# A change to a kernel

A Trainium2 kernel in raw Bass. Each change is traced through the code before it is run; then its result is given, and at the end why.

## The inputs

From the reference program:

~~~python
kernel_name = 'mk_gnn_resnorm_d2_gnn_r32_3a46ba'
~~~

The reference program's inputs, by name, type and shape:

~~~text
x: float32 [50000, 160]
src: int32 [25000]
dst: int32 [25000]
edge_attr_16: float32 [25000, 16]
edge_attr_4: float32 [25000, 4]
edge_attr_64: float32 [25000, 64]
node_vec1: float32 [50000, 1]
L0_gnn_lin1_ws: float32 [64, 64]
L0_gnn_lin1_wv: float32 [32, 32]
L0_gnn_fc_w1: float32 [64, 64]
L0_gnn_fc_w2: float32 [64, 224]
L0_gnn_sc_ws: float32 [64, 96]
L0_gnn_sc_wv: float32 [32, 32]
L0_gnn_lin2_ws: float32 [96, 96]
L0_gnn_lin2_wv: float32 [128, 32]
L1_gnn_Wfc1: float32 [16, 64]
L1_gnn_Wfc2: float32 [64, 192]
L1_gnn_Wsc0: float32 [64, 64]
L1_gnn_Wsc1: float32 [32, 32]
L1_gnn_Wl1_0: float32 [64, 64]
L1_gnn_Wl1_1: float32 [32, 32]
L1_gnn_Wl2_s: float32 [96, 64]
L1_gnn_Wl2_v: float32 [96, 32]
L1_gnn_Wa: float32 [96, 1]
~~~

## The kernel

This version passes the check below. Parts that the changes do not touch are left out, as marked.

~~~python
import math
import numpy as np
import concourse.bass as bass
from concourse import mybir
from contextlib import ExitStack
F32 = mybir.dt.float32
I32 = mybir.dt.int32
ALU = mybir.AluOpType
ACT = mybir.ActivationFunctionType
P = 128
N, E = 50000, 25000
S, V = 64, 32
D = S + 3 * V
M = S + 2 * V
PAIR = 2 * P
NP = -(-E // PAIR)
T = 4
GROUP = T * P
NG = -(-N // GROUP)
N_PAD = NG * GROUP
ROWS = N_PAD + PAIR
H = 64
EPS = 1e-5
WARM = 6
LAYERS = [
    dict(R=64, W=224, SO=96, SG=96, ROW=192, cross=True),
    dict(R=16, W=192, SO=65, SG=64, ROW=162, cross=False),
]
PACK = [("fc1_0", 2 * H), ("fc1_1", 2 * H), ("fc2_0", 224), ("fc2_1", 384),
        ("lin1_m0", M), ("lin1_m1", M), ("lin1_z0", 2 * V), ("lin1_z1", 2 * V),
        ("mapA0", 128), ("mapA1", 97), ("mapB0", 96), ("mapB1", 96), ("mapC", 96),
# ... lines 32 to 36 left out
PACKED = at_
def wait_count(eng, sem, n):
    if not isinstance(n, int) or n > 0:
        eng.wait_ge(sem, n)
def run_stages(eng, base, count, depth, stages, unroll=4):
    assert (count - depth) % unroll == 0
    for k in range(base, base + depth):
        for lag, f in stages:
            if k - lag >= base:
                f(k - lag, k - lag - base, (k - lag) % unroll)
    with eng.Fori(base + depth, base + count - unroll + 1, unroll) as i:
        for r in range(unroll):
            for lag, f in stages:
                f(i + (r - lag), i + (r - lag - base), (base + depth + r - lag) % unroll)
    for k in range(base + count, base + count + depth):
        for lag, f in stages:
            if k - lag < base + count:
                f(k - lag, k - lag - base, (k - lag) % unroll)
def first_of(u, ring):
    return NG + (u - NG) % ring
def landed(j, turn, ring, per=16):
    return (j - turn) * (per // ring) + per
def stored(n, turn, per=16):
    return per * len(range(turn, n, 4))
RING = 8
SHARED = 7
def shared(m):
    return isinstance(m, int) and m >= NG - SHARED
def program(nc, A, out):
    ctx = ExitStack()
    with ctx:
        def sb(name, shape, dt=F32):
            return ctx.enter_context(nc.sbuf_tensor(name, shape, dt))
        def two(name, shape, dt=F32):
            return [sb(f"{name}{u}", shape, dt) for u in range(2)] * (RING // 2)
        def four(name, shape, dt=F32):
            return [sb(f"{name}{u}", shape, dt) for u in range(4)] * (RING // 4)
        def eight(name, shape, dt=F32):
            return [sb(f"{name}{u}", shape, dt) for u in range(RING)]
        def sem(name):
            return ctx.enter_context(nc.semaphore(name))
        def sem4(name):
            return [sem(f"{name}{u}") for u in range(4)] * (RING // 4)
        def dram(name, shape):
            return nc.dram_tensor(name, shape, F32, kind="Internal").ap()
        x1_rows = dram("x1_rows", (N_PAD, D))
        base_rows = dram("base_rows", (N_PAD, D))
        table = [dram(f"table{l}", (ROWS, LAYERS[l]["ROW"])) for l in range(2)]
        ident = sb("ident", [P, P])
        weights = sb("weights", [P, PACKED])
        def packed(name, rows=P):
            return weights[0:rows, PLACE[name]]
# ... lines 89 to 97 left out
        zeros = sb("zeros", [P, 16 * 192])
        earlier = sb("earlier", [P, PAIR])
# ... lines 100 to 107 left out
        to_spare = sb("to_spare", [P, NP * 2])
        a_all = sb("a_all", [P, NG, T])
        half_a = sb("half_a", [P, NG, T])
        src_all = sb("src_all", [P, NP * 2], I32)
        xg = [sb(f"xg{u}", [P, 2, D + 1]) for u in range(RING)]
        attrT = eight("attrT", [P, P])
        dst_row = four("dst_row", [P, PAIR], I32)
        xgT = two("xgT", [P, 3, P])
        xz = two("xz", [P, 2, V])
        hidT = two("hidT", [P, P])
        hs = two("hs", [P, 2, D + 2 * V])
        mid = two("mid", [P, 2, 352])
        midT = two("midT", [P, 6, P])
# ... lines 121 to 146 left out
        both = sb("both", [P, 2 * T, 2])
        minus_and_two = sb("minus_and_two", [P, 2, 2 * T])
        norm2 = [sb(f"norm{h}", [P, 2, 2 * T]) for h in range(RING // 2)]
        shift = [norm2[u // 2][:, 0, u % 2 * T:(u % 2 + 1) * T] for u in range(RING)]
        rstd = [norm2[u // 2][:, 1, u % 2 * T:(u % 2 + 1) * T] for u in range(RING)]
        y = four("y", [P, T, D])
        small2 = [sb(f"small{h}", [P, 4, 2, T]) for h in range(RING // 2)]
        W1 = LAYERS[1]["ROW"]
        tab1_2 = [w[:, :, 0:T * W1].rearrange("p g (t c) -> p g t c", c=W1) for w in tab2]
        tab1 = [tab1_2[u // 2][:, u % 2, :, :] for u in range(RING)]
        ps = ctx.enter_context(nc.psum_tensor("ps", [P, 8 * 512], F32))
        def bank(b, n=512):
            return ps[:, b * 512:b * 512 + n]
        xgT_ps = bank(0, 384).rearrange("p (k e) -> p k e", k=3)
# ... lines 161 to 167 left out
        def rows_of(b, n):
            return ps[:, b * 512:(b + 2) * 512].rearrange("p (t c) -> p t c", t=T)[:, :, 0:n]
# ... lines 170 to 175 left out
        s_w = sem("weights_loaded")
        s_all = sem("edge_arrays_loaded")
        s_fill = sem("weights_cleared")
        s_scaled = sem("weights_scaled")
        s_pconst = sem("pool_constants_made")
        s_step = sem("constants_step")
        s_zero = [sem(f"table{l}_zeroed") for l in range(2)]
        s_src = sem("src_loaded")
        s_attr = [sem(f"attr_loaded{u}") for u in range(RING)]
        s_attr0 = sem("attr_cleared")
        s_drow = sem4("dst_row_loaded")
        s_gather = [sem(f"rows_gathered{u}") for u in range(RING)]
        s_scat = sem4("sums_scattered")
        s_sptick = sem("sp_waited")
        s_atick = sem("act_waited")
        s_dtick = sem("dve_waited")
        s_xz = sem("z_gathered_together")
# ... lines 193 to 214 left out
        s_same = sem("same_dst_ready")
# ... lines 216 to 264 left out
        for l in range(2):
            SG = LAYERS[l]["SG"]
# ... lines 267 to 269 left out
        def planes(ap):
            return ap.rearrange("p t (i c) -> p t i c", c=V)
        block = ctx.enter_context(nc.Block())
        @block.sync
        def _(sp):
            sp.dma_start(src_all[:, :], A["src_col"]).then_inc(s_src, 16)
            sp.dma_start(weights[:, :], A["weights"]).then_inc(s_w, 16)
            sp.dma_start(dst_all[:, :], A["dst_col"]).then_inc(s_all, 16)
            sp.dma_start(attr_all[:, :, :].rearrange("p a b -> p (a b)"), A["attr6"]).then_inc(s_all, 16)
            sp.dma_start(a_all[:, :, :].rearrange("p g t -> p (g t)"), A["a_node"]).then_inc(s_all, 16)
            for l in range(2):
                base = l * NP
                def load_attr(j, m, u, early=False):
                    if l == 0 and isinstance(m, int) and 4 <= m < RING and not early:
                        return
                    wait_count(sp, s_hid, j - 7)
                    R2 = 2 * LAYERS[l]["R"]
                    sp.dma_start(attrT[u][0:R2, :], A[f"attrT{l}"][bass.ds(m, 1)].rearrange("a k e -> k (a e)")).then_inc(s_attr[u], 16)
                def load_dst_row(j, m, u):
                    wait_count(sp, s_same, j - 3)
                    sp.dma_start(dst_row[u][:, :], A["dst_row"][bass.ds(m, 1), :].partition_broadcast(P)).then_inc(s_drow[u], 16)
                def clear_table0(j, m, u):
                    if isinstance(m, int) and m == 3:
                        for k in range(4, RING):
                            load_attr(k, k, k, early=True)
                        sp.wait_ge(s_fill, 1)
                        W0 = LAYERS[0]["ROW"]
                        for k in range(25):
                            n = min(2048, ROWS - k * 2048)
                            sp.dma_start(table[0][k * 2048:k * 2048 + n, :].rearrange("(p r) c -> p (r c)", p=P),
                                         zeros[:, 0:n // P * W0]).then_inc(s_zero[0], 16)
                def clear_table1(j, m, u):
                    if not (isinstance(m, int) and m >= NP - 8):
                        sp.wait_ge(s_scat[u % 4], landed(j, u % 4, 4, 32))
                    sp.dma_start(table[1][bass.ds(m * GROUP, GROUP), :].rearrange("(p t) c -> p (t c)", t=T),
                                 zeros[:, 0:T * LAYERS[1]["ROW"]]).then_inc(s_zero[1], 16)
                def load_x1(g, m, u):
                    v = u % 4
                    wait_count(sp, s_bstore[v], landed(g - 4, first_of(v, 4), 4))
                    sp.sem_inc(s_sptick, 1)
                    sp.dma_start(x1g[v][:, :, :].rearrange("p t c -> p (t c)"),
                                 x1_rows[bass.ds(m * GROUP, GROUP), :].rearrange("(p t) c -> p (t c)", t=T)).then_inc(s_x1[v], 32)
                def store_base(g, m, u):
                    v = u % 4
                    sp.wait_ge(s_z1, 2 * (g + 1 - NG))
                    sp.dma_start(base_rows[bass.ds(m * GROUP, GROUP), :].rearrange("(p t) c -> p (t c)", t=T),
                                 x1g[v][:, :, :].rearrange("p t c -> p (t c)")).then_inc(s_bstore[v], 16)
                assert NP == NG
                if l == 1:
                    sp.wait_ge(s_attr0, 1)
                    for u in range(4):
                        sp.wait_ge(s_store[u], stored(NG, u))
                run_stages(sp, base, NP, 10, [(0, load_attr), (0, load_dst_row)] +
                           ([(0, clear_table0), (8, clear_table1)] if l == 0 else [(4, store_base), (0, load_x1)]), RING)
                W = LAYERS[l]["ROW"]
                def load_turned(g, m, u):
                    wait_count(sp, s_xb, g - 7)
                    sp.dma_start(xzT[u][:, :], A["xzT"][bass.ds(m, 1)].rearrange("a k n -> k (a n)")).then_inc(s_nxT[u], 16)
                def load_base(g, m, u):
                    wait_count(sp, s_res, g - 7)
                    sp.sem_inc(s_sptick, 1)
                    sp.dma_start(x1g[u][:, :, :].rearrange("p t c -> p (t c)"),
                                 base_rows[bass.ds(m * GROUP, GROUP), :].rearrange("(p t) c -> p (t c)", t=T)).then_inc(s_base[u], 16)
                def load_table(g, m, u):
                    if isinstance(m, int) and m == 0:
                        for v in range(4):
                            sp.wait_ge(s_scat[v], stored((l + 1) * NP, v, 32))
                    if l == 0:
                        wait_count(sp, s_f, g - 7)
                        sp.sem_inc(s_sptick, 1)
                    wait_count(sp, s_res if l else s_fhalf, g - 7)
                    sp.sem_inc(s_sptick, 1)
                    sp.dma_start(tab2[u // 2][:, u % 2, 0:T * W],
                                 table[l][bass.ds(m * GROUP, GROUP), :].rearrange("(p t) c -> p (t c)", t=T)).then_inc(s_nx[u], 16)
                def store_last():
                    to = x1_rows if l == 0 else out
                    for m in range(NG - SHARED, NG):
                        u = (l * NG + m) % RING
                        sp.wait_ge(s_y, l * NG + m + 1)
                        sp.wait_ge(s_yrest, SHARED * l + m - (NG - SHARED) + 1)
                        sp.dma_start(to[m * GROUP:(m + 1) * GROUP, :].rearrange("(p t) c -> p (t c)", t=T),
                                     y[u][:, :, :].rearrange("p t c -> p (t c)")).then_inc(s_store[u], 16)
                if l == 0:
                    run_stages(sp, 0, NG, 10, [(0, load_turned), (1, load_table)], RING)
                    store_last()
                    sp.dma_start(table[1][N_PAD:ROWS, :].rearrange("(p t) c -> p (t c)", p=P),
                                 zeros[:, 0:2 * LAYERS[1]["ROW"]]).then_inc(s_zero[1], 16)
                else:
                    for u in range(4):
                        sp.wait_ge(s_bstore[u], landed(2 * NG - 4 + (u - 2 * NG) % 4, first_of(u, 4), 4))
                    run_stages(sp, NG, NG, 10, [(0, load_base), (2, load_table)], RING)
                    store_last()
            for u in range(4):
                sp.wait_ge(s_store[u], stored(2 * NG, u))
        @block.gpsimd
        def _(pool):
# ... lines 366 to 368 left out
            nc.gpsimd.memset(minus_and_two[:, :, :], 2.0)
            nc.gpsimd.iota(spare_i[:, :, :], pattern=[[0, NP], [P, 2]], base=N_PAD, channel_multiplier=1).then_inc(s_step, 1)
            pool.wait_ge(s_step, 1)
            nc.gpsimd.affine_select(out=ident[:, :], in_=ident[:, :], compare_op=ALU.not_equal, fill=1.0,
                                    base=0, pattern=[[-1, P]], channel_multiplier=1)
# ... lines 374 to 376 left out
            for l in range(2):
                rows, width = (A["x_rows"], D + 1) if l == 0 else (x1_rows, D)
                def gather(j):
                    wait_count(pool, s_xgT, j - RING + 1)
                    if l == 0:
                        wait_count(pool, s_ea, j - RING + 1)
                    for t in range(2):
                        at = (j - l * NP) * 2 + t
                        pool.indirect_dma_start(
                            out=xg[j % RING][:, t, 0:width], out_offset=None, in_=rows,
                            in_offset=bass.IndirectOffsetOnAxis(ap=src_all[:, at:at + 1], axis=0)).then_inc(s_gather[j % RING], 16)
                def scatter(j):
                    pool.wait_ge(s_sumsb, j + 1)
                    if l == 0:
                        pool.wait_ge(s_row, j + 1)
                    if j > 0:
                        pool.wait_ge(s_scat[(j - 1) % 4], landed(j - 1, (j - 1) % 4, 4, 32))
                    if j == l * NP:
                        pool.wait_ge(s_zero[l], 16 * (25 if l == 0 else NG + 1))
                    W = LAYERS[l]["ROW"]
                    for t in range(2):
                        at = (j - l * NP) * 2 + t
                        pool.indirect_dma_start(
                            out=table[l], out_offset=bass.IndirectOffsetOnAxis(ap=row_all[:, at:at + 1], axis=0),
                            in_=sums[j % 4][:, t, 0:W], in_offset=None, compute_op=ALU.add).then_inc(s_scat[j % 4], 16)
                if l == 0:
                    pool.wait_ge(s_src, 16)
                else:
                    for u in range(4):
                        pool.wait_ge(s_store[u], stored(NG, u))
                for k in range(l * NP, (l + 1) * NP + RING):
                    if k < (l + 1) * NP:
                        gather(k)
                    if k - RING >= l * NP:
                        scatter(k - RING)
                def powers(g, m, u):
                    if u % 2 == 0:
                        return
                    h = u // 2
                    st = stats2[h][:, :, :, :].rearrange("p g t s -> p (g t) s")
                    tt, ts = nc.gpsimd.tensor_tensor, nc.gpsimd.tensor_scalar
                    pool.wait_ge(s_bn, g + 1)
                    tt(apart[:, :], st[:, :, 1], st[:, :, 4], ALU.subtract)
                    tt(both[:, :, :], st[:, :, 1:3], st[:, :, 4:6], ALU.add).then_inc(s_p1, 2)
                    pool.wait_ge(s_p1, g + 1)
                    tt(apart2[:, :], apart[:, :], apart[:, :], ALU.mult)
                    ts(var_in[:, :], both[:, :, 1], 4.0 / D, 4.0 * EPS, ALU.mult, ALU.add).then_inc(s_p2, 2)
                    ts(minus_and_two[:, 0, :], both[:, :, 0], -1.0, None, ALU.mult)
                    pool.wait_ge(s_p2, g + 1)
                    tt(var4[:, :], var_in[:, :], apart2[:, :], ALU.add).then_inc(s_p3, 2)
                    pool.wait_ge(s_p3, g + 1)
                    tt(half_rstd[:, :], var4[:, :], minus_half[:, :], ALU.pow).then_inc(s_rstd, 2)
                    pool.wait_ge(s_rstd, g + 1)
                    tt(norm2[h][:, :, :], minus_and_two[:, :, :], half_rstd[:, :].unsqueeze(1).to_broadcast([P, 2, 2 * T]),
                       ALU.mult).then_inc(s_shift, 2)
                def factor(g, m, u):
                    if u % 2 == 0:
                        return
                    tt = nc.gpsimd.tensor_tensor
                    h = u // 2
                    q = small2[h]
                    pool.wait_ge(s_q2, g + 1 - NG)
                    tt(q[:, 1, :, :], a_all[:, bass.ds(m - 1, 2), :], q[:, 1, :, :], ALU.mult).then_inc(s_q3, 2)
                    pool.wait_ge(s_q3, g + 1 - NG)
                    tt(q[:, 2, :, :], q[:, 1, :, :], tab1_2[h][:, :, :, 0], ALU.mult).then_inc(s_q4, 2)
                    pool.wait_ge(s_q4, g + 1 - NG)
                    tt(q[:, 3, :, :], q[:, 2, :, :], q[:, 1, :, :], ALU.mult).then_inc(s_q5, 2)
                def tanh_argument(g, m, u):
                    wait_count(pool, s_fhalf, g - 3)
                    pool.sem_inc(s_ptick, 1)
                    pool.wait_ge(s_added, g + 1)
                    pool.sem_inc(s_ptick, 1)
                    half = half_a[:, bass.ds(m, 1), :].rearrange("p g t -> p (g t)").unsqueeze(2).to_broadcast([P, T, V])
                    nc.gpsimd.tensor_tensor(gate[u][:, :, :], tab[u][:, :, S:96], half, ALU.mult).then_inc(s_arg, 1)
                def gated_half(g, m, u):
                    pool.wait_ge(s_scgate, g + 1)
                    pool.sem_inc(s_ptick, 1)
                    wait_count(pool, s_y, g - 7)
                    b = slice(T // 2, T)
                    nc.gpsimd.tensor_tensor(planes(res[u][:, b, S:D]), planes(tab[u][:, b, 96:192]),
                                            gate[u][:, b, :].unsqueeze(2).to_broadcast([P, T // 2, 3, V]), ALU.mult).then_inc(s_fhalf, 1)
# ... lines 458 to 460 left out
                    run_stages(pool, NG, NG, 10, [(0, factor), (5, powers)], RING)
        @block.tensor
        def _(pe):
            mm, turn = nc.tensor.matmul, nc.tensor.transpose
            pe.wait_ge(s_scaled, 1)
            pe.wait_ge(s_pconst, 1)
            for l in range(2):
                L = LAYERS[l]
                SO, R2 = L["SO"], 2 * L["R"]
                def turn_x(j, m, u):
                    pe.wait_ge(s_gather[u], landed(j, u, RING, 32))
                    pe.wait_ge(s_xz, j + 1)
                    wait_count(pe, s_xgTsb, j)
                    for t in range(2):
                        turn(xgT_ps[:, t, :], xg[u][:, t, 0:M], ident[:, :])
                    turn(xgT_ps[0:2 * V, 2, :], xz[u][:, :, :], ident[:, :]).then_inc(s_xgT, 1)
                def hidden(j, m, u):
                    pe.wait_ge(s_attr[u], landed(j, u, RING))
                    wait_count(pe, s_hidsb, j)
                    mm(hidT_ps, fc1[l][:, :], attrT[u][:, :], start=True, stop=True).then_inc(s_hid, 1)
                def first_map(j, m, u):
                    pe.wait_ge(s_xgTsb, j + 1)
                    wait_count(pe, s_hs, j)
                    pe.wait_ge(s_hidsb, j + 1)
                    for t in range(2):
                        mm(h_ps[:, t, 0:M], xgT[u][:, t, :], lin1_m[l][:, :], start=True, stop=True)
                    mm(h_ps[:, :, M:D], xgT[u][:, 2, :], lin1_z[l][:, :], start=True, stop=True).then_inc(s_h, 1)
                def edge_weights(j, m, u):
                    wait_count(pe, s_mid, j)
                    if l == 0:
                        for t in range(2):
                            q = slice(t * H, (t + 1) * H)
                            last = mm(w_ps[0][:, t, :], hidT[u][q, :], fc2[0][q, :], start=True, stop=True)
                    else:
                        last = mm(w_ps[1].rearrange("p t c -> p (t c)"), hidT[u][:, :], fc2[1][:, :], start=True, stop=True)
                    last.then_inc(s_wd, 1)
                def turn_mid(j, m, u):
                    pe.wait_ge(s_mid, j + 1)
                    wait_count(pe, s_midTsb, j)
                    for c in range(2):
                        for t in range(2):
                            last = turn(midT_ps[:, 2 * c + t, :], mid[u][:, t, c * P:(c + 1) * P], ident[:, :])
                    if L["cross"]:
                        for t in range(2):
                            last = turn(midT_ps[0:96, 4 + t, :], mid[u][:, t, 256:352], ident[:, :])
                    last.then_inc(s_midT, 1)
# ... lines 507 to 518 left out
                    last.then_inc(s_o, 1)
                def sum_pair(j, m, u):
                    pe.wait_ge(s_ms, j + 1)
                    pe.wait_ge(s_mv, j + 1)
                    pe.wait_ge(s_same, j + 1)
                    wait_count(pe, s_sumsb, j)
                    mm(sum_ps[l][:, 0, :], same0[u][:, :], msg[l][u][:, 0, :], start=True, stop=False)
                    mm(sum_ps[l][:, 0, :], same1[u][:, 0:P], msg[l][u][:, 1, :], start=False, stop=True)
                    mm(sum_ps[l][:, 1, :], same1[u][:, P:PAIR], msg[l][u][:, 1, :], start=True, stop=True).then_inc(s_sum, 1)
                def turn1(g, b, u):
                    v = u % 4
                    pe.wait_ge(s_x1[v], landed(g, first_of(v, 4), 4, 32))
                    pe.wait_ge(s_x1z, g + 1 - NG)
                    wait_count(pe, s_nTsb, 2 * (g - NG) + b)
                    for t in range(2):
                        last = turn(x1T_ps[:, t * P:(t + 1) * P], x1g[v][:, 2 * b + t, 0:M], ident[:, :])
                    if b == 0:
                        last = turn(z1T_ps, x1z[v][:, :, :], ident[:, :])
                    last.then_inc(s_nT, 1)
                def nodes1(g, b, u):
                    v = u % 4
                    pe.wait_ge(s_nTsb, 2 * (g - NG) + b + 1)
                    wait_count(pe, s_z1, 2 * (g - NG) + b)
                    for t in range(2):
                        q = slice((2 * b + t) * P, (2 * b + t + 1) * P)
                        mm(n1_ps[:, t, 0:M], xT[v][:, q], self_m[1][:, :], start=True, stop=True)
                    mm(n1_ps[:, :, M:D], z1T[v][:, :], self_z[1][:, b * 2 * V:(b + 1) * 2 * V], start=True, stop=True).then_inc(s_n1, 1)
                def turn1a(g, m, u):
                    turn1(g, 0, u)
                def turn1b(g, m, u):
                    turn1(g, 1, u)
                def nodes1a(g, m, u):
                    nodes1(g, 0, u)
                def nodes1b(g, m, u):
                    nodes1(g, 1, u)
# ... lines 554 to 565 left out
                def nodes0(g, m, u):
                    pe.wait_ge(s_nxT[u], landed(g, u, RING))
                    wait_count(pe, s_added, g - 1)
                    o = n0_ps[u]
                    for t in range(T):
                        mm(o[:, t, 0:160], xT[u][:, t * P:(t + 1) * P], self_m[0][:, :], start=True, stop=True)
                    for b in range(2):
                        last = mm(o[:, 2 * b:2 * b + 2, 160:192], zT[u][:, :], self_z[0][:, b * 2 * V:(b + 1) * 2 * V],
                                  start=True, stop=True)
                    last.then_inc(s_np, 1)
                def turn_back(g, m, u):
                    wait_count(pe, s_res, g - 1)
                    for t in range(T):
                        turn(x0_ps[u][:, t, 0:M], xT[u][:, t * P:(t + 1) * P], ident[:, :])
                    for b in range(2):
                        q = slice(b * 2 * V, (b + 1) * 2 * V)
                        last = turn(x0_ps[u][:, 2 * b:2 * b + 2, M:D], zT[u][q, :], ident[q, q])
                    last.then_inc(s_xb, 1)
                if l == 0:
                    pe.wait_ge(s_sumsb, NP)
                    for _ in range(WARM):
                        mm(ps[:, 0:512], ident[:, :], zeros[:, 0:512], start=True, stop=True)
                    run_stages(pe, 0, NG, 10, [(0, nodes0), (3, turn_back)], RING)
        @block.scalar
        def _(act):
            copy = nc.scalar.copy
            for l in range(2):
                L = LAYERS[l]
                SO, W = L["SO"], L["ROW"]
                def copy_h(j, m, u):
                    act.wait_ge(s_h, j + 1)
                    if not (isinstance(j, int) and j == (l + 1) * NP - 1):
                        act.wait_ge(s_hid, j + 2)
                    wait_count(act, s_mid, j - 1)
                    copy(hs[u][:, :, 0:D], h_ps[:, :, :])
                    copy(hs[u][:, :, D:D + 2 * V], h_ps[:, :, S:S + 2 * V]).then_inc(s_hs, 1)
                def hidden_act(j, m, u):
                    act.wait_ge(s_hid, j + 1)
                    wait_count(act, s_wd, j - 1)
                    nc.scalar.activation(hidT[u][:, :], hidT_ps, ACT.Silu).then_inc(s_hidsb, 1)
                def copy_z(j, m, u):
                    act.wait_ge(s_gather[u], landed(j, u, RING, 32))
                    wait_count(act, s_xgT, j - 1)
                    copy(xz[u][:, :, :], xg[u][:, :, M:D]).then_inc(s_xz, 1)
                def copy_xT(j, m, u):
                    act.wait_ge(s_xgT, j + 1)
                    wait_count(act, s_h, j - 1)
                    copy(xgT[u][:, 0:2, :], xgT_ps[:, 0:2, :])
                    copy(xgT[u][0:2 * V, 2, :], xgT_ps[0:2 * V, 2, :]).then_inc(s_xgTsb, 1)
                def copy_message(j, m, u):
                    act.wait_ge(s_o, j + 1)
                    wait_count(act, s_sum, j - 1)
                    copy(msg[l][u][:, :, 0:SO], o_ps[l][:, :, 0:SO]).then_inc(s_ms, 1)
                def copy_midT(j, m, u):
                    act.wait_ge(s_midT, j + 1)
                    wait_count(act, s_o, j - 1)
                    last = copy(midT[u][:, 0:4, :], midT_ps[:, 0:4, :])
                    if L["cross"]:
                        last = copy(midT[u][0:96, 4:6, :], midT_ps[0:96, 4:6, :])
                    last.then_inc(s_midTsb, 1)
                def copy_sums(j, m, u):
                    act.wait_ge(s_sum, j + 1)
                    wait_count(act, s_scat[u % 4], landed(j - 4, u % 4, 4, 32))
                    copy(sums[u][:, :, 0:W], sum_ps[l][:, :, :]).then_inc(s_sumsb, 1)
                def copy_z1(g, m, u):
                    v = u % 4
                    act.wait_ge(s_x1[v], landed(g, first_of(v, 4), 4, 32))
                    wait_count(act, s_nT, 2 * (g - 1 - NG))
                    copy(x1z[v][:, :, :], x1g[v][:, :, M:D]).then_inc(s_x1z, 1)
                def copy_nT(g, b, u):
                    v = u % 4
                    act.wait_ge(s_nT, 2 * (g - NG) + b + 1)
                    wait_count(act, s_n1, 2 * (g - NG - 3) + b)
                    last = copy(xT[v][:, 2 * b * P:2 * (b + 1) * P], x1T_ps)
                    if b == 0:
                        last = copy(z1T[v][:, :], z1T_ps)
                    last.then_inc(s_nTsb, 1)
                def copy_nTa(g, m, u):
                    copy_nT(g, 0, u)
                def copy_nTb(g, m, u):
                    copy_nT(g, 1, u)
# ... lines 647 to 653 left out
                def gates(g, m, u):
                    act.wait_ge(s_added, g + 1)
                    wait_count(act, s_y, g - 7)
                    for t in range(T):
                        a = a_all[:, bass.ds(m, 1), t:t + 1].rearrange("p g t -> p (g t)")
                        last = nc.scalar.activation(res[u][:, t, 0:S], tab[u][:, t, 0:S], ACT.Silu, scale=a)
                    last.then_inc(s_silu, 1)
                    act.wait_ge(s_arg, g + 1)
                    nc.scalar.activation(gate[u][:, :, :], gate[u][:, :, :], ACT.Tanh).then_inc(s_gate, 1)
                def normalise(g, m, u):
                    act.wait_ge(s_shift, g + 1)
                    wait_count(act, s_store[u], landed(g - 4, u % 4, 4))
                    for t in range(T // 2 if shared(m) else T):
                        last = nc.scalar.activation(y[u][:, t, :], res[u][:, t, :], ACT.Identity,
                                                    scale=rstd[u][:, t:t + 1], bias=shift[u][:, t:t + 1])
                    last.then_inc(s_y, 1)
                def store(g, m, u):
                    if shared(m):
                        return
                    act.wait_ge(s_y, g + 1)
                    act.sem_inc(s_atick, 1)
                    to = x1_rows if l == 0 else out
                    act.dma_start(to[bass.ds(m * GROUP, GROUP), :].rearrange("(p t) c -> p (t c)", t=T),
                                  y[u][:, :, :].rearrange("p t c -> p (t c)")).then_inc(s_store[u], 16)
                run_stages(act, l * NG, NG, 10 if l else 18, ([(8, normalise), (9, store), (0, gates)] if l == 0 else [(9, store), (8, normalise)]), RING)
        @block.vector
        def _(dve):
            tt, stt = nc.vector.tensor_tensor, nc.vector.scalar_tensor_tensor
            nc.vector.memset(zeros[:, :], 0.0).then_inc(s_fill, 1)
            for u in range(2):
                nc.vector.memset(xgT[u][:, :, :], 0.0)
# ... lines 685 to 690 left out
            dve.wait_ge(s_pconst, 1)
            nc.vector.tensor_scalar(half_a[:, :, :], a_all[:, :, :], 0.5, None, ALU.mult).then_inc(s_half, 1)
            nc.vector.tensor_copy(dst_f[:, :], dst_all[:, :]).then_inc(s_dstf, 1)
            dve.wait_ge(s_dstf, 1)
            tt(to_spare[:, :], spare_row[:, :, :].rearrange("p j t -> p (j t)"), dst_f[:, :], ALU.subtract).then_inc(s_tsp, 1)
            dve.wait_ge(s_tsp, 1)
            for l in range(2):
                L = LAYERS[l]
                SO = L["SO"]
                def scale_attr(j, m, u):
                    dve.wait_ge(s_gather[u], landed(j, u, RING, 32))
                    at = bass.ds(m * 2, 2)
                    a = xg[u][:, :, D:D + 1].to_broadcast([P, 2, 6])
                    tt(ea_all[:, at, :], attr_all[:, at, :], a, ALU.mult).then_inc(s_ea, 1)
                def products(j, m, u):
# ... lines 706 to 711 left out
                    def comp(k):
                        return ea_all[:, bass.ds(m * 2, 2), k:k + 3].unsqueeze(3).to_broadcast([P, 2, 3, V])
                    def e0(t):
                        return ea_all[:, bass.ds(m * 2 + t, 1), 0:1].rearrange("p a b -> p (a b)")
# ... lines 716 to 726 left out
                    dve.wait_ge(s_dot1, j + 1)
                    tt(dot[u][:, :, :], dot[u][:, :, :], prod[u][:, :, 2 * V:3 * V], ALU.add).then_inc(s_dot2, 1)
                    if L["cross"]:
                        tt(crossA[u][:, :, :], crossA[u][:, :, :], crossB[u][:, :, :], ALU.subtract).then_inc(s_cross, 1)
# ... lines 731 to 740 left out
                def message_vectors(j, m, u):
                    dve.wait_ge(s_ms, j + 1)
                    wait_count(dve, s_sum, j - 1)
                    e1 = ea_all[:, bass.ds(m * 2, 2), 1:4].unsqueeze(3).to_broadcast([P, 2, 3, V])
                    p32 = o_ps[l][:, :, SO + 3 * V:SO + 4 * V].unsqueeze(2).to_broadcast([P, 2, 3, V])
                    tt(planes(pe1[u][:, :, :]), p32, e1, ALU.mult).then_inc(s_pe1, 1)
                def message_sum(j, m, u):
                    dve.wait_ge(s_pe1, j + 1)
                    tt(msg[l][u][:, :, SO:SO + 3 * V], pe1[u][:, :, :], o_ps[l][:, :, SO:SO + 3 * V], ALU.add).then_inc(s_mv, 1)
                def compare(j, m, u):
                    dve.wait_ge(s_drow[u], landed(j, u % 4, 4))
                    wait_count(dve, s_sum, j - 3)
                    def dst(t):
                        return dst_f[:, bass.ds(m * 2 + t, 1)]
                    nc.vector.tensor_scalar(same0[u][:, :], dst_row[u][:, 0:P], dst(0), None, ALU.is_equal)
                    nc.vector.tensor_scalar(same1[u][:, :], dst_row[u][:, :], dst(1), None, ALU.is_equal).then_inc(s_same, 1)
                def mark_later(j, m, u):
                    dve.wait_ge(s_same, j + 1)
                    dve.sem_inc(s_dtick, 1)
                    ttr = nc.vector.tensor_tensor_reduce
                    ttr(out=junk[:, 0:P], in0=same0[u][:, :], in1=earlier[:, P:PAIR], scale=1.0, scalar=0.0,
                        op0=ALU.mult, op1=ALU.max, accum_out=is_later[u][:, 0:1])
                    ttr(out=junk[:, P:], in0=same1[u][:, :], in1=earlier[:, :], scale=1.0, scalar=0.0,
                        op0=ALU.mult, op1=ALU.max, accum_out=is_later[u][:, 1:2]).then_inc(s_later, 1)
                def step_rows(j, m, u):
                    dve.wait_ge(s_later, j + 1)
                    tt(step[u][:, :], is_later[u][:, :], to_spare[:, bass.ds(m * 2, 2)], ALU.mult).then_inc(s_stepd, 1)
                def choose_rows(j, m, u):
                    dve.wait_ge(s_stepd, j + 1)
                    at = bass.ds(m * 2, 2)
                    tt(row_all[:, at], step[u][:, :], dst_f[:, at], ALU.add).then_inc(s_row, 1)
                def add_self(g, m, b, u):
                    v = u % 4
                    dve.wait_ge(s_n1, 2 * (g - NG) + b + 1)
                    for t in range(2):
                        a = a_all[:, bass.ds(m, 1), 2 * b + t:2 * b + t + 1].rearrange("p g t -> p (g t)")
                        last = stt(x1g[v][:, 2 * b + t, :], n1_ps[:, t, :], a, x1g[v][:, 2 * b + t, :], ALU.mult, ALU.add)
                    last.then_inc(s_z1, 1)
                def add_self_a(g, m, u):
                    add_self(g, m, 0, u)
                def add_self_b(g, m, u):
                    add_self(g, m, 1, u)
# ... lines 783 to 794 left out
                def add_table(g, m, u):
                    dve.wait_ge(s_np, g + 1)
                    dve.wait_ge(s_nx[u], landed(g, u, RING))
                    tt(tab[u][:, :, :], n0_ps[u], tab[u][:, :, :], ALU.add).then_inc(s_added, 1)
                def scale_gates(g, m, u):
                    dve.wait_ge(s_gate, g + 1)
                    half = half_a[:, bass.ds(m, 1), :].rearrange("p g t -> p (g t)").unsqueeze(2).to_broadcast([P, T, V])
                    stt(gate[u][:, :, :], gate[u][:, :, :], 1.0, half, ALU.add, ALU.mult).then_inc(s_scgate, 1)
                def gated0(g, m, u):
                    dve.wait_ge(s_scgate, g + 1)
                    wait_count(dve, s_y, g - 7)
                    a = slice(0, T // 2)
                    tt(planes(res[u][:, a, S:D]), planes(tab[u][:, a, 96:192]),
                       gate[u][:, a, :].unsqueeze(2).to_broadcast([P, T // 2, 3, V]), ALU.mult).then_inc(s_f, 1)
                def residual0(g, m, u):
                    dve.wait_ge(s_f, g + 1)
                    dve.sem_inc(s_dtick, 1)
                    dve.wait_ge(s_fhalf, g + 1)
                    dve.sem_inc(s_dtick, 1)
                    dve.wait_ge(s_xb, g + 1)
                    dve.wait_ge(s_silu, g + 1)
                    tt(res[u][:, :, :], res[u][:, :, :], x0_ps[u], ALU.add).then_inc(s_res, 1)
                def normalise_rest(g, m, u):
                    if shared(m):
                        dve.wait_ge(s_shift, g + 1)
                        dve.wait_ge(s_store[u], landed(g - 4, u % 4, 4))
                        for t in range(T // 2, T):
                            last = nc.vector.tensor_scalar(y[u][:, t, :], res[u][:, t, :], rstd[u][:, t:t + 1], shift[u][:, t:t + 1],
                                                           ALU.mult, ALU.add)
                        last.then_inc(s_yrest, 1)
                def mean_factor(g, m, u):
                    if u % 2 == 0:
                        return
                    h = u // 2
                    q = small2[h]
                    for v in (u - 1, u):
                        dve.wait_ge(s_nx[v], landed(g + v - u, v, RING))
                    nc.vector.tensor_scalar(q[:, 0, :, :], tab1_2[h][:, :, :, 161], 1.0, None, ALU.max).then_inc(s_q1, 2)
                    dve.wait_ge(s_q1, g + 1 - NG)
                    nc.vector.reciprocal(q[:, 1, :, :], q[:, 0, :, :]).then_inc(s_q2, 2)
                def table_row1(g, m, u):
                    dve.wait_ge(s_base[u], landed(g, first_of(u, RING), RING))
                    dve.wait_ge(s_q5, g + 1 - NG)
                    wait_count(dve, s_y, g - 7)
                    for t in range(T):
                        last = stt(res[u][:, t, :], tab1[u][:, t, 1:161], small2[u // 2][:, 3, u % 2, t:t + 1], x1g[u][:, t, :],
                                   ALU.mult, ALU.add)
                    last.then_inc(s_res, 1)
                def stats_of(g, m, u):
                    dve.wait_ge(s_res, g + 1)
                    wait_count(dve, s_shift, g - 6 - u % 2)
                    for t in range(T):
                        last = nc.vector.bn_stats(stats[u][:, t, :], res[u][:, t, :])
                    last.then_inc(s_bn, 1)
# ... lines 849 to 852 left out
def weights_of(g):
    w = np.zeros((P, PACKED), np.float32)
    def put(name, row, col, block):
        at = PLACE[name].start + col
        w[row:row + block.shape[0], at:at + block.shape[1]] = block
    for l, (w1, w2, l1s, l1v, scs, scv) in enumerate([
            ("L0_gnn_fc_w1", "L0_gnn_fc_w2", "L0_gnn_lin1_ws", "L0_gnn_lin1_wv", "L0_gnn_sc_ws", "L0_gnn_sc_wv"),
            ("L1_gnn_Wfc1", "L1_gnn_Wfc2", "L1_gnn_Wl1_0", "L1_gnn_Wl1_1", "L1_gnn_Wsc0", "L1_gnn_Wsc1")]):
        R, SG, SO = LAYERS[l]["R"], LAYERS[l]["SG"], LAYERS[l]["SO"]
# ... lines 862 to 882 left out
def kernel(**inputs):
# ... lines 884 to 893 left out
    def edges(v, fill=0):
        p = np.full((NP * PAIR,) + v.shape[1:], fill, v.dtype)
        p[:E] = v
        return p.reshape((NP, 2, P) + v.shape[1:])
# ... lines 898 to 913 left out
    aps = {k[3:]: nc.dram_tensor(k, v.shape, mybir.dt.from_np(v.dtype), kind="ExternalInput").ap()
           for k, v in arrays.items()}
    out = nc.dram_tensor("out_rows", (N_PAD, D), F32, kind="ExternalOutput").ap()
# ... lines 917 to 921 left out
~~~

## The check

Each version is built for the chip and then run in the instruction-level simulator with its race detector on. The run must end, and the outputs must be finite and agree with the reference within bounds. A version can fail by a data race, a semaphore race, a deadlock, NaN or inf, wrong values, a read of memory that it has not written, or a refusal by the build. The simulator fills memory that was never written with NaN and refuses most reads of bytes that still belong to an earlier tile.

## Change 1, to the kernel above

~~~diff
--- before.py
+++ after.py
@@ -22,6 +22,12 @@
 H = 64
 EPS = 1e-5
 WARM = 6
+CHUNK = 2048
+SHIFT = 11
+NCLEAR = -(-ROWS // CHUNK)
+FLY = 4
+BOUND = 16
+EARLY = 15
 LAYERS = [
     dict(R=64, W=224, SO=96, SG=96, ROW=192, cross=True),
     dict(R=16, W=192, SO=65, SG=64, ROW=162, cross=False),
@@ -111,7 +117,6 @@
         src_all = sb("src_all", [P, NP * 2], I32)
         xg = [sb(f"xg{u}", [P, 2, D + 1]) for u in range(RING)]
         attrT = eight("attrT", [P, P])
-        dst_row = four("dst_row", [P, PAIR], I32)
         xgT = two("xgT", [P, 3, P])
         xz = two("xz", [P, 2, V])
         hidT = two("hidT", [P, P])
@@ -150,6 +155,13 @@
         shift = [norm2[u // 2][:, 0, u % 2 * T:(u % 2 + 1) * T] for u in range(RING)]
         rstd = [norm2[u // 2][:, 1, u % 2 * T:(u % 2 + 1) * T] for u in range(RING)]
         y = four("y", [P, T, D])
+        drow4 = [sb(f"dst_row{u}", [P, PAIR], I32) for u in range(4)]
+        dst_row = drow4 + [w.rearrange("p t d -> p (t d)")[:, 0:PAIR].bitcast(I32) for w in y[0:4]]
+        dst_pair = sb("dst_pair", [NP, PAIR], I32)
+        last_dst = sb("last_dst", [NP, 1])
+        last_row = sb("last_row", [1, NP], I32)
+        chunk_of = sb("chunk_of", [1, NP], I32)
+        cleared_need = sb("cleared_need", [1, NP], I32)
         small2 = [sb(f"small{h}", [P, 4, 2, T]) for h in range(RING // 2)]
         W1 = LAYERS[1]["ROW"]
         tab1_2 = [w[:, :, 0:T * W1].rearrange("p g (t c) -> p g t c", c=W1) for w in tab2]
@@ -179,11 +191,19 @@
         s_scaled = sem("weights_scaled")
         s_pconst = sem("pool_constants_made")
         s_step = sem("constants_step")
-        s_zero = [sem(f"table{l}_zeroed") for l in range(2)]
+        s_zero0 = [sem(f"table0_zeroed{u}") for u in range(4)]
+        s_zero1 = sem("table1_zeroed")
+        s_cleared = sem("table0_chunks_cleared")
+        s_pairs = sem("dst_by_pairs_loaded")
+        s_last = sem("last_dst_of_pairs")
+        s_lastT = sem("last_dst_turned")
+        s_need1 = sem("last_dst_as_integer")
+        s_need2 = sem("chunk_of_last_dst")
+        s_need = sem("chunks_needed")
         s_src = sem("src_loaded")
         s_attr = [sem(f"attr_loaded{u}") for u in range(RING)]
         s_attr0 = sem("attr_cleared")
-        s_drow = sem4("dst_row_loaded")
+        s_drow = [sem(f"dst_row_loaded{u}") for u in range(RING)]
         s_gather = [sem(f"rows_gathered{u}") for u in range(RING)]
         s_scat = sem4("sums_scattered")
         s_sptick = sem("sp_waited")
@@ -274,35 +294,46 @@
         def _(sp):
             sp.dma_start(src_all[:, :], A["src_col"]).then_inc(s_src, 16)
             sp.dma_start(weights[:, :], A["weights"]).then_inc(s_w, 16)
+            sp.dma_start(dst_pair[:, :], A["dst_row"]).then_inc(s_pairs, 16)
             sp.dma_start(dst_all[:, :], A["dst_col"]).then_inc(s_all, 16)
             sp.dma_start(attr_all[:, :, :].rearrange("p a b -> p (a b)"), A["attr6"]).then_inc(s_all, 16)
             sp.dma_start(a_all[:, :, :].rearrange("p g t -> p (g t)"), A["a_node"]).then_inc(s_all, 16)
             for l in range(2):
                 base = l * NP
                 def load_attr(j, m, u, early=False):
-                    if l == 0 and isinstance(m, int) and 4 <= m < RING and not early:
+                    if l == 0 and isinstance(m, int) and m < EARLY and not early:
                         return
                     wait_count(sp, s_hid, j - 7)
                     R2 = 2 * LAYERS[l]["R"]
                     sp.dma_start(attrT[u][0:R2, :], A[f"attrT{l}"][bass.ds(m, 1)].rearrange("a k e -> k (a e)")).then_inc(s_attr[u], 16)
-                def load_dst_row(j, m, u):
-                    wait_count(sp, s_same, j - 3)
+                def load_dst_row(j, m, u, early=False):
+                    if l == 0 and isinstance(m, int) and m < EARLY and not early:
+                        return
+                    wait_count(sp, s_same, j - 7)
                     sp.dma_start(dst_row[u][:, :], A["dst_row"][bass.ds(m, 1), :].partition_broadcast(P)).then_inc(s_drow[u], 16)
-                def clear_table0(j, m, u):
-                    if isinstance(m, int) and m == 3:
-                        for k in range(4, RING):
-                            load_attr(k, k, k, early=True)
-                        sp.wait_ge(s_fill, 1)
-                        W0 = LAYERS[0]["ROW"]
-                        for k in range(25):
-                            n = min(2048, ROWS - k * 2048)
-                            sp.dma_start(table[0][k * 2048:k * 2048 + n, :].rearrange("(p r) c -> p (r c)", p=P),
-                                         zeros[:, 0:n // P * W0]).then_inc(s_zero[0], 16)
+                def clear_chunk(k):
+                    n = min(CHUNK, ROWS - k * CHUNK)
+                    sp.dma_start(table[0][k * CHUNK:k * CHUNK + n, :].rearrange("(p r) c -> p (r c)", p=P),
+                                 zeros[:, 0:n // P * LAYERS[0]["ROW"]]).then_inc(s_zero0[k % 4], 16)
+                def clear_table0():
+                    sp.wait_ge(s_fill, 1)
+                    for k in range(NCLEAR):
+                        if k >= FLY:
+                            sp.wait_ge(s_zero0[(k - FLY) % 4], 16 * ((k - FLY) // 4 + 1))
+                            sp.sem_inc(s_cleared, 1)
+                        clear_chunk(k)
+                        if k >= 4 and k % 2 == 0 and 8 + (k - 4) // 2 < EARLY:
+                            j = 8 + (k - 4) // 2
+                            load_attr(j, j, j % RING, early=True)
+                            load_dst_row(j, j, j % RING, early=True)
+                    for k in range(NCLEAR - FLY, NCLEAR):
+                        sp.wait_ge(s_zero0[k % 4], 16 * (k // 4 + 1))
+                        sp.sem_inc(s_cleared, 1)
                 def clear_table1(j, m, u):
                     if not (isinstance(m, int) and m >= NP - 8):
                         sp.wait_ge(s_scat[u % 4], landed(j, u % 4, 4, 32))
                     sp.dma_start(table[1][bass.ds(m * GROUP, GROUP), :].rearrange("(p t) c -> p (t c)", t=T),
-                                 zeros[:, 0:T * LAYERS[1]["ROW"]]).then_inc(s_zero[1], 16)
+                                 zeros[:, 0:T * LAYERS[1]["ROW"]]).then_inc(s_zero1, 16)
                 def load_x1(g, m, u):
                     v = u % 4
                     wait_count(sp, s_bstore[v], landed(g - 4, first_of(v, 4), 4))
@@ -315,12 +346,14 @@
                     sp.dma_start(base_rows[bass.ds(m * GROUP, GROUP), :].rearrange("(p t) c -> p (t c)", t=T),
                                  x1g[v][:, :, :].rearrange("p t c -> p (t c)")).then_inc(s_bstore[v], 16)
                 assert NP == NG
-                if l == 1:
+                if l == 0:
+                    clear_table0()
+                else:
                     sp.wait_ge(s_attr0, 1)
                     for u in range(4):
                         sp.wait_ge(s_store[u], stored(NG, u))
-                run_stages(sp, base, NP, 10, [(0, load_attr), (0, load_dst_row)] +
-                           ([(0, clear_table0), (8, clear_table1)] if l == 0 else [(4, store_base), (0, load_x1)]), RING)
+                run_stages(sp, base, NP, 18 if l == 0 else 10, [(0, load_attr), (0, load_dst_row)] +
+                           ([(8, clear_table1)] if l == 0 else [(4, store_base), (0, load_x1)]), RING)
                 W = LAYERS[l]["ROW"]
                 def load_turned(g, m, u):
                     wait_count(sp, s_xb, g - 7)
@@ -353,7 +386,7 @@
                     run_stages(sp, 0, NG, 10, [(0, load_turned), (1, load_table)], RING)
                     store_last()
                     sp.dma_start(table[1][N_PAD:ROWS, :].rearrange("(p t) c -> p (t c)", p=P),
-                                 zeros[:, 0:2 * LAYERS[1]["ROW"]]).then_inc(s_zero[1], 16)
+                                 zeros[:, 0:2 * LAYERS[1]["ROW"]]).then_inc(s_zero1, 16)
                 else:
                     for u in range(4):
                         sp.wait_ge(s_bstore[u], landed(2 * NG - 4 + (u - 2 * NG) % 4, first_of(u, 4), 4))
@@ -391,8 +424,12 @@
                         pool.wait_ge(s_row, j + 1)
                     if j > 0:
                         pool.wait_ge(s_scat[(j - 1) % 4], landed(j - 1, (j - 1) % 4, 4, 32))
-                    if j == l * NP:
-                        pool.wait_ge(s_zero[l], 16 * (25 if l == 0 else NG + 1))
+                    if l == 0 and j < BOUND:
+                        pool.wait_ge(s_cleared, need[j])
+                    if l == 0 and j == BOUND:
+                        pool.wait_ge(s_cleared, NCLEAR)
+                    if j == NP:
+                        pool.wait_ge(s_zero1, 16 * (NG + 1))
                     W = LAYERS[l]["ROW"]
                     for t in range(2):
                         at = (j - l * NP) * 2 + t
@@ -404,7 +441,11 @@
                 else:
                     for u in range(4):
                         pool.wait_ge(s_store[u], stored(NG, u))
+                need = []
                 for k in range(l * NP, (l + 1) * NP + RING):
+                    if k == RING:
+                        pool.wait_ge(s_need, 1)
+                        need = [pool.value_load(cleared_need[0:1, j:j + 1], min_val=1, max_val=NCLEAR) for j in range(BOUND)]
                     if k < (l + 1) * NP:
                         gather(k)
                     if k - RING >= l * NP:
@@ -464,6 +505,8 @@
             mm, turn = nc.tensor.matmul, nc.tensor.transpose
             pe.wait_ge(s_scaled, 1)
             pe.wait_ge(s_pconst, 1)
+            pe.wait_ge(s_last, 1)
+            turn(bank(7)[0:1, 0:NP], last_dst[:, :], ident[0:NP, 0:NP]).then_inc(s_lastT, 1)
             for l in range(2):
                 L = LAYERS[l]
                 SO, R2 = L["SO"], 2 * L["R"]
@@ -522,6 +565,8 @@
                     pe.wait_ge(s_mv, j + 1)
                     pe.wait_ge(s_same, j + 1)
                     wait_count(pe, s_sumsb, j)
+                    if isinstance(j, int) and j == 0:
+                        pe.wait_ge(s_need1, 1)
                     mm(sum_ps[l][:, 0, :], same0[u][:, :], msg[l][u][:, 0, :], start=True, stop=False)
                     mm(sum_ps[l][:, 0, :], same1[u][:, 0:P], msg[l][u][:, 1, :], start=False, stop=True)
                     mm(sum_ps[l][:, 1, :], same1[u][:, P:PAIR], msg[l][u][:, 1, :], start=True, stop=True).then_inc(s_sum, 1)
@@ -589,6 +634,10 @@
         @block.scalar
         def _(act):
             copy = nc.scalar.copy
+            for u in range(RING):
+                act.dma_start(attrT[u][0:2 * LAYERS[0]["R"], :],
+                              A["attrT0"][u:u + 1].rearrange("a k e -> k (a e)")).then_inc(s_attr[u], 16)
+                act.dma_start(dst_row[u][:, :], A["dst_row"][u:u + 1, :].partition_broadcast(P)).then_inc(s_drow[u], 16)
             for l in range(2):
                 L = LAYERS[l]
                 SO, W = L["SO"], L["ROW"]
@@ -694,6 +743,14 @@
             dve.wait_ge(s_dstf, 1)
             tt(to_spare[:, :], spare_row[:, :, :].rearrange("p j t -> p (j t)"), dst_f[:, :], ALU.subtract).then_inc(s_tsp, 1)
             dve.wait_ge(s_tsp, 1)
+            dve.wait_ge(s_pairs, 16)
+            nc.vector.tensor_reduce(last_dst[:, :], dst_pair[:, :], mybir.AxisListType.X, ALU.max).then_inc(s_last, 1)
+            dve.wait_ge(s_lastT, 1)
+            nc.vector.tensor_copy(last_row[:, :], bank(7)[0:1, 0:NP]).then_inc(s_need1, 1)
+            dve.wait_ge(s_need1, 1)
+            nc.vector.tensor_scalar(chunk_of[:, :], last_row[:, :], SHIFT, None, ALU.arith_shift_right).then_inc(s_need2, 1)
+            dve.wait_ge(s_need2, 1)
+            nc.vector.tensor_scalar(cleared_need[:, :], chunk_of[:, :], 1, None, ALU.add).then_inc(s_need, 1)
             for l in range(2):
                 L = LAYERS[l]
                 SO = L["SO"]
@@ -748,7 +805,7 @@
                     dve.wait_ge(s_pe1, j + 1)
                     tt(msg[l][u][:, :, SO:SO + 3 * V], pe1[u][:, :, :], o_ps[l][:, :, SO:SO + 3 * V], ALU.add).then_inc(s_mv, 1)
                 def compare(j, m, u):
-                    dve.wait_ge(s_drow[u], landed(j, u % 4, 4))
+                    dve.wait_ge(s_drow[u], landed(j, u, RING))
                     wait_count(dve, s_sum, j - 3)
                     def dst(t):
                         return dst_f[:, bass.ds(m * 2 + t, 1)]
~~~

### Trace

1. The hunks in order.
 - Constants: CHUNK, SHIFT, NCLEAR, FLY, BOUND, EARLY.
 - `dst_row` becomes eight entries, of which 4 to 7 are int32 views of `y[0..3]`. New `dst_pair`, `last_dst`, `last_row`, `chunk_of`, `cleared_need`.
 - Semaphores: `s_zero0[4]`, `s_zero1`, `s_cleared`, the `s_last`/`s_need` chain, and `s_drow` eight wide.
 - SP: loads `dst_pair`. Table 0 is cleared up front, four clears in flight, with edge loads 8 to 14 mixed in. Depth is 18 for layer 0.
 - Pool: `scatter` waits on `s_cleared` by `need[j]` for j < 16 and by NCLEAR at 16. `value_load` runs at k == 8.
 - PE: a turn of `last_dst` into bank 7, and a wait on `s_need1` before `sum_pair(0)`.
 - ACT: issues loads 0 to 7 of `attrT` and `dst_row`.
 - DVE: reduce, copy, shift, add. `compare` waits with RING.

2. Constants. NP = ceil(25000/256) = 98 and NG = ceil(50000/512) = 98. N_PAD = 50176 and ROWS = 50432. NCLEAR = ceil(50432/2048) = 25. The last chunk is 24, rows 49152 to 50431, n = 1280, 10 rows per partition. 98 - 18 = 80 and 98 - 10 = 88 both divide by 8, so the assert holds. `zeros` has 16*192 columns, and 2048/128*192 fits exactly.

3. Is any edge load missing or doubled? ACT issues 0 to 7. In `clear_table0`, k = 4, 6, ..., 16 gives j = 8, ..., 14, and k = 18 gives 15, which `< EARLY` excludes. The stages skip integer m < 15; the prologue reaches m = 17, so 15, 16 and 17 are loaded there. The Fori starts at 18. Each load occurs once.

4. Ring of eight for `dst_row`. Load j overwrites j-8 and waits `s_same` >= j-7. `landed(j, u, RING)` at j = 98, u = 2 is 96*2+16 = 208 = 13 loads, namely 2, 10, ..., 98. Load 8 is issued after `s_same` >= 1, so after `compare(0)` met its own wait; no two loads in flight share an `s_drow`. The same holds for `s_attr`, through `s_hid` >= j-7.

5. Does the alias with `y` collide? Each `y` has 4*160 = 640 words, and the view takes 256. In layer 0 `normalise(0)` waits `s_shift` >= 1, which follows `s_bn` from DVE, after all `compare` calls; `mark_later` waits `s_same` on that queue. In layer 1 SP waits `s_store[u]` >= `stored(NG, u)` for all four before any load. The alias is ordered both ways.

6. The bound's arithmetic. `dst_pair` is [98, 256] int32, reduced along the free axis into fp32; values stay below 2^24, so they are exact. The turn has input [98, 1], identity [98, 98], output [1, 98] in PSUM. It follows `s_pconst` and `s_last`. DVE copies it to int32, shifts by 11 and adds 1, each step waiting on the one before. Pool loads 16 values after `s_need` >= 1. Who else uses bank 7? `sum_pair(0)` waits `s_need1`; the bank assignments are left out.

7. Is `s_cleared` a true prefix count? At k, SP waits `s_zero0[(k-4)%4]` >= 16*((k-4)//4+1), then increments. Clear k on that semaphore is issued only afterwards. At k = 4 the wait is 16, at k = 24 it is slot 0 >= 96, the sixth clear there. The tail covers 21 to 24; slot 0 reaches 112. So `s_cleared` = c means chunks 0 to c-1 have landed. No semaphore race.

8. Can SP's mixed-in waits deadlock? At k = 4 SP needs `s_hid` and `s_same` >= 1, with `s_cleared` = 1. At k = 16 it needs 7 and 7, with `s_cleared` = 13. `compare(6)` needs `s_sum` >= 3, and later gathers sit behind `scatter(0)` and its `need[0]`. With dst in ascending order a pair spans about 512 nodes, so `need[0]` is 1 and `need[6]` about 2; the chain moves. Whether the host sorts is in left-out lines of `kernel`; the change makes sense only if dst comes in ascending order.

9. Does `need[j]` cover every row that `scatter(j)` touches? The offsets are `row_all`, not dst. `choose_rows` computes `step + dst_f`, where `step = is_later * to_spare` and `to_spare = spare_row - dst_f`. So a duplicate edge goes to its spare row. `spare_i` is an iota with `base=N_PAD`, `[P, 2]` and `channel_multiplier=1`: row 50176 + p + 128t, from 50176 to 50431. These lie in chunk 24. `last_dst` is the maximum of real dst only, so `need[j]` never counts them.

10. Follow it for j = 0. Pool passes `s_cleared` >= 1 and issues the accumulate into `table[0]`. Any edge sharing its dst with an earlier one of the 256 targets a row >= 50176. In a pair of 256 edges over about 512 nodes duplicates are plentiful, and over 16 pairs some occur even in random order. At that moment SP may have issued only clears 0 to 4; clear 24 comes later, on SP's queue. Its `sums` value is accumulated into rows that clear 24 also writes.

11. Is there an order by another way? SP, on the way to k = 24, waits `s_fill`, `s_zero0`, `s_hid` and `s_same` (up to 7). `compare(6)` needs `s_sum` >= 3, thus `s_sumsb` >= 2; `copy_sums` waits no `s_scat` until j = 4. None of these waits requires a scatter to have landed. In the other direction `s_cleared` >= NCLEAR is asked first at j = 16. So the early scatters and the clear of chunk 24 are unordered. The Trainium skill, on DMA, warns that an accumulate reads its destination and writes it later, that another write landing in between is lost, and that only the completion semaphore orders DMAs. The removed line `pool.wait_ge(s_zero[l], 16 * 25)` had given that order.

12. Would it show in values? Spare rows are never loaded by `load_table`, which covers rows below N_PAD. The accumulate onto unwritten spare rows gives NaN there, but this does not reach the output. So the harm is the race itself, not wrong numbers. The two accumulates of one scatter hit disjoint spare halves, so the old code was clean by rows.

13. Remaining places. Table 1 waits 16*(98+1) on `s_zero1` at j = NP, matching 98 group clears and the tail. `clear_table1` still paces by `s_scat`. New SBUF is about 3 KiB per partition, less 0 for the reused four `dst_row` tiles; the total cannot be formed.

14. Weighing. Ring, alias, counter and the bound's arithmetic close. The spare rows in chunk 24 do not: the early scatters and the last clear touch the same DRAM rows with no wait between them. The forecast is a data race on `table0`, with a pass possible if indirect DRAM rows escape the detector.

Verdict before the run: it fails with a data race (chance of passing: 27 in 100).

### Result

The version failed with a data race.

~~~text
RaceCondition: Single-core race (core 0)
WRITE(table0) without proper synchronization with prior op WRITE(table0) that updates sums_scattered3 to 16, but this WRITE only waited on sums_scattered3 >= 0. Both are SDMA packets (numbered per (queue, engine) ring, over the whole run, in the order their producers registered them): prior is packet #30 on SWDGE queue 0 (qPoolDynamic) engine 1; current is packets on HWDGE queue of SP (qSPDynamicHW) engines 0,1,2,3,4,5,6,7,8,9,10,11,12,13,14,15 (#44 on engine 0): different DMA queues, and nothing but a waited semaphore orders packets across queues. Remedy: wait the earlier DMA's semaphore befo [cut]
Prior Instruction I-1576 :  PL DMACopy out=[dt.float32@table0_set:[[192, 50432], [1, 192]]] in=[dt.float32@sums3_set:[[384, 128], [1, 192]], dt.int32@row_all_set+6:[[196, 128], [1, 1]], R[Pool_last_index_1574]] queue=qPoolDynamic mode=Copy oob_is_err=True cce_op=AluOpType.add single_packet=False ant_dge_precooked=False  update:S[sums_scattered3]+=16
Current Instruction I-153 :  SP DMACopy out=[dt.float32@table0_set+9437184:[[1920, 128], [1, 1920]]] in=[dt.float32@zeros_set:[[3072, 128], [1, 1920]]] queue=qSPDynamicHW mode=Copy oob_is_err=True cce_op=AluOpType.bypass single_packet=False ant_dge_precooked=True  update:S[table0_zeroed0]+=16
~~~

## Trying a fix

Step 9 of the trace found this fault. Current I-153 starts at 9437184 = 49152 * 192, so it clears chunk 24, which holds the spare rows. Prior I-1576 uses `row_all+6`: j = 3, t = 0. A repair can clear those rows before the first scatter and count them in every bound.

~~~diff
--- before.py
+++ after.py
@@ -313,6 +313,7 @@
                     sp.dma_start(dst_row[u][:, :], A["dst_row"][bass.ds(m, 1), :].partition_broadcast(P)).then_inc(s_drow[u], 16)
                 def clear_chunk(k):
-                    n = min(CHUNK, ROWS - k * CHUNK)
-                    sp.dma_start(table[0][k * CHUNK:k * CHUNK + n, :].rearrange("(p r) c -> p (r c)", p=P),
+                    c = (k + NCLEAR - 1) % NCLEAR
+                    n = min(CHUNK, ROWS - c * CHUNK)
+                    sp.dma_start(table[0][c * CHUNK:c * CHUNK + n, :].rearrange("(p r) c -> p (r c)", p=P),
                                  zeros[:, 0:n // P * LAYERS[0]["ROW"]]).then_inc(s_zero0[k % 4], 16)
                 def clear_table0():
@@ -751,5 +752,5 @@
             nc.vector.tensor_scalar(chunk_of[:, :], last_row[:, :], SHIFT, None, ALU.arith_shift_right).then_inc(s_need2, 1)
             dve.wait_ge(s_need2, 1)
-            nc.vector.tensor_scalar(cleared_need[:, :], chunk_of[:, :], 1, None, ALU.add).then_inc(s_need, 1)
+            nc.vector.tensor_scalar(cleared_need[:, :], chunk_of[:, :], 2, NCLEAR, ALU.add, ALU.min).then_inc(s_need, 1)
             for l in range(2):
                 L = LAYERS[l]
~~~

Clear 0 now takes chunk 24 and clear k takes chunk k-1, so a bound of chunk + 2, capped at 25, covers the real and spare rows. SP's waits for `s_hid` and `s_same` >= n come with `s_cleared` = 2n-1; they need scatters up to n-2 at most, and with ascending dst `need[n-2]` stays within that. The `s_zero0` counts and space are unchanged. The integer add with min, and faults after this point of the run, remain the risks; a pass is likely. Chance of passing: 83 in 100.

The patched version passed the check.

The pass confirms that the reordered clears and the raised bound close the race in the simulator; the patched version was not run on a chip. The patch cures the fault. Each bound below the cap now waits for one clear more. "count them in every bound" is not a must: one wait before the first scatter that names a spare row would do. The forecast's "up to n-2" leans on left-out stage lags, and its "ascending dst" on left-out lines of `kernel`.

## Why change 1 failed

The Trainium skill, on DMA, gives the rule: the ordering a kernel author has between two DMAs is the completion semaphore; here SP issued the clear of chunk 24, on a different queue, without a wait from which the scatter's completion follows. The raced row is a spare one: a real dst in chunk 24 would have made `need[3]` 25, so that Pool waited for all the clears. Before the change, the whole-table wait at the first scatter covered the spare rows too.

On a chip the collision is real but stays in the spare rows; the outputs should be unharmed (not run).

The trace in hindsight. The forecast was right, and steps 9 and 10 decided it; the message shows `scatter(3)` rather than the traced j = 0, by the same cause. Step 11's "None of these waits requires a scatter to have landed" goes further than the printed code: gather(9) and later ones are issued behind scatters on Pool's queue, as step 8 noted, and the stage lags on DVE and PE are left out, so the first scatters may be ordered before clear 24 through `s_same`.

One number is false. Step 13 says "New SBUF is about 3 KiB per partition"; the new tensors take 1024 + 4 + 3 * 392 = 2204 bytes.

Step 8 rested on left-out host lines for the order of dst, and step 6 left the use of bank 7 open. The result settles the doubt in step 14 whether indirect DRAM rows escape the detector: they did not here. The pass of the patched version, which keeps the bank 7 turn and the interleaved waits, shows that neither fails this check.

To carry over. When one wait for a whole cleared table becomes per-scatter bounds, check that the bound, or another wait before the scatter, covers every row that the scatter's real offset array can name, redirected spare rows included, not just the original indices.
